# Causal attention, then six windowed-attention GEGLU layers over 2048 tokens

A Trainium2 kernel in raw Bass, and a series of changes to it. Each change is traced through the code, then its result is given.

The kernel runs one causal attention stage with 16 heads of width 8, and then six layers of windowed attention with a gated feed-forward, mostly in one SBUF arena that the second stage lays out afresh. In the second stage `flat` walks 16 tiles of 128 tokens per layer on every engine but the sync engine, which has its own loop over the tiles, with the work of earlier tiles interleaved in each trip. TensorE writes the eight PSUM banks, ScalarE and VectorE read them back, GpSimd builds the rotary `table`, multiplies by sines, passes key halos and scales `prob`, and the sync engine moves data and weights. Only counted semaphores order the engines, most waits of the second stage being set from the tile index or a helper count such as `passes(t, l)`. `kT` holds two halves by tile parity, and columns 0 to 31 of each half are for the last 32 keys of the tile before.

## The inputs

The reference program's inputs, by name, type and shape:

~~~text
L0_attn_x: float32 [1, 2048, 128]
L0_attn_Wq: float32 [128, 128]
L0_attn_bq: float32 [128]
L0_attn_Wk: float32 [128, 128]
L0_attn_bk: float32 [128]
L0_attn_Wv: float32 [128, 128]
L0_attn_bv: float32 [128]
L0_attn_Wo: float32 [128, 128]
L0_attn_bo: float32 [128]
L0_ffn_Wqkv: float32 [6, 128, 3072]
L0_ffn_q_scale: float32 [6, 64]
L0_ffn_k_scale: float32 [6, 64]
L0_ffn_Wo: float32 [6, 1024, 128]
L0_ffn_ln_g: float32 [6, 128]
L0_ffn_ln_b: float32 [6, 128]
L0_ffn_W1: float32 [6, 128, 682]
L0_ffn_b1: float32 [6, 682]
L0_ffn_W2: float32 [6, 341, 128]
L0_ffn_b2: float32 [6, 128]
~~~

## The kernel

This version passes the check below. Parts that the changes do not touch are left out, as marked.

~~~python
from contextlib import ExitStack
import numpy as np
import concourse.bass as bass
from concourse import mybir
F32 = mybir.dt.float32
BF16 = mybir.dt.bfloat16
ALU = mybir.AluOpType
ACT = mybir.ActivationFunctionType
AX = mybir.AxisListType
P = 128
T, C = 2048, 128
NT = T // P
EPS = 1e-5
H1, D1 = 16, 8
HG, NHG = 4, 4
NPAIR = 9
ROWS = NPAIR * D1
QC = 512
NQC = T // QC
SCALE1 = 1.0 / float(np.sqrt(np.float32(D1)))
L, H, DH, W = 6, 16, 64, 32
INNER = H * DH
FF = int(C * 4 * 2 / 3)
WPT = P // W
NTILE = L * NT
PHASES = 4
QK_SCALE = 8.0
NEG = -3.0e38
# ... lines 29 to 100 left out
def build(nc, a, out):
    steps, pieces, order = schedule()
    NS = len(steps)
    NPC = len(pieces)
    nc.disable_value_cache = True
    with ExitStack() as ctx:
        def sb(name, shape, dt=F32):
            return ctx.enter_context(nc.sbuf_tensor(name, shape, dt))
        def sem(name):
            return ctx.enter_context(nc.semaphore(name))
        bank = ctx.enter_context(nc.psum_tensor("bank", [P, 8, 512], F32))
        qk_parts = nc.dram_tensor("qk_parts", (2, 3, P, T), BF16, kind="Internal").ap()
        max_parts = nc.dram_tensor("max_parts", (NHG, 3, HG * NT, P), BF16, kind="Internal").ap()
# ... lines 114 to 129 left out
        back = sb("back", [P, P])
        centre = sb("centre", [P, P])
        mean = sb("mean", [P, 1])
        one = sb("one", [P, 1])
        pattern = sb("pattern", [P, 2 * W], BF16)
        pattern8 = sb("pattern8", [P, 8, 2 * W], BF16)
        select = sb("select", [P, 2, P], BF16)
        arena = sb("arena", [P, 30976])
        used = [0]
        def part(*shape, dt=F32):
            size = int(np.prod(shape)) // (2 if dt == BF16 else 1)
            v = arena[:, used[0]:used[0] + size]
            used[0] += size
            assert used[0] <= 30976, used
            if dt != F32:
                v = v.bitcast(dt)
            if len(shape) == 1:
                return v
            names = "abcdef"[:len(shape)]
            return v.rearrange(f"p ({' '.join(names)}) -> p {' '.join(names)}",
                               **{n: d for n, d in zip(names[1:], shape[1:])})
        qst = part(2, HG, T, dt=BF16)
        kst = part(2, HG, T, dt=BF16)
        ring = part(8, QC)
        _ = part(QC, 4)
        used[0] -= 4 * QC
        o_sb = part(QC)
        vaug = part(NT, H1, D1 + 1)
        vcur = part(NT, HG, D1 + 1)
        pmax = part(HG * NT, 2)
        negm = part(P)
        mrest = part(P)
        mpart = part(3, P, dt=BF16)
        trik = part(QC, dt=BF16)
        triq = part(P, dt=BF16)
        rden = part(HG * NQC)
        xn = arena[:, 4096:6144].rearrange("p (t c) -> p t c", t=NT)
        xnT = arena[:, 6144:8192]
        raw = arena[:, 12288:14336]
        parts_q, parts_k = ([arena[:, o + 1024 * i:o + 1024 * (i + 1)].bitcast(BF16) for i in range(3)]
                            for o in (14336, 17408))
        z = arena[:, 0:2048].rearrange("p (t c) -> p t c", t=NT)
        zsq = arena[:, 2048:4096].rearrange("p (t c) -> p t c", t=NT)
        y1T = arena[:, 4096:6144]
        stage_1 = used[0]
        table = part(PHASES, L, 2, 2, DH)
        used[0] = 0
        qkn = part(2, H, DH)
        rots = part(2, H, DH)
        sq = part(2 * H * DH)
        resid = part(T + 1)
        mid = part(T + 1)
        part(2)
        qT = part(8, P)
        kT = part(2, 8, W + P)
        vv = part(2, WPT, 8, DH)
        prob = part(8, 2, 2 * W)
        probT = part(8, P)
        attT = part(8, P)
        ss = part(2 * H)
        rt = part(2 * H)
        rn = part(2 * H)
        eps = part(1)
        smax, ssum, rsum = part(H), part(H), part(H)
        xc, rstd, dev = part(P), part(1), part(2)[:, 0:1]
        xsq, xcg, xn2 = (part(P) for _ in range(3))
        gg = part(3, P)
        hT = part(3, P)
        assert used[0] <= stage_1
        w_in = sb("w_in", [P, 4, C])
        b_qk = sb("b_qk", [P, 2])
        b_vo = sb("b_vo", [P, 2, C])
        a_ready = sem("a_ready")
        all_done = sem("all_done")
        attT_read = sem("attT_read")
        back_read = sem("back_read")
        back_ready = sem("back_ready")
        bias_in = sem("bias_in")
        const_in = sem("const_in")
        den_ready = sem("den_ready")
        dev_ready = sem("dev_ready")
        exp_done = sem("exp_done")
        gate_ready = sem("gate_ready")
        gelu_ready = sem("gelu_ready")
        hT_ready = sem("hT_ready")
        ident_in = sem("ident_in")
        identb_ready = sem("identb_ready")
        kT_read = sem("kT_read")
        kT_ready = sem("kT_ready")
        k_cos = sem("k_cos")
        k_norm = sem("k_norm")
        k_passed = sem("k_passed")
        k_proj = sem("k_proj")
        k_rot = sem("k_rot")
        k_sin = sem("k_sin")
        k_sq = sem("k_sq")
        k_ss = sem("k_ss")
        last_read = sem("last_read")
        last_ready = sem("last_ready")
        ln_ready = sem("ln_ready")
        max_in = sem("max_in")
        max_out = sem("max_out")
        max_step = sem("max_step")
        mpart_ready = sem("mpart_ready")
        negmT_ready = sem("negmT_ready")
        negm_ready = sem("negm_ready")
        oT_read = sem("oT_read")
        oT_ready = sem("oT_ready")
        o_read = sem("o_read")
        ones_in = sem("ones_in")
        out_done = sem("out_done")
        pT_read = sem("pT_read")
        pT_ready = sem("pT_ready")
        parts_out = sem("parts_out")
        parts_ready = sem("parts_ready")
        pattern_ready = sem("pattern_ready")
        piece_read = sem("piece_read")
        piece_ready = sem("piece_ready")
        prob_ready = sem("prob_ready")
        pv_done = sem("pv_done")
        pv_ready = sem("pv_ready")
        qT_read = sem("qT_read")
        qT_ready = sem("qT_ready")
        q_cos = sem("q_cos")
        q_norm = sem("q_norm")
        q_proj = sem("q_proj")
        q_rot = sem("q_rot")
# ... lines 257 to 275 left out
        ss_ready = sem("ss_ready")
        stack_clear = sem("stack_clear")
        stack_in = sem("stack_in")
        sumsq_ready = sem("sumsq_ready")
# ... lines 280 to 284 left out
        v_ready = sem("v_ready")
        var_ready = sem("var_ready")
        vaug_ready = sem("vaug_ready")
        vcur_ready = sem("vcur_ready")
# ... lines 289 to 313 left out
        NCONST = 12
        NSTACK = 19
        block = ctx.enter_context(nc.Block())
        def weights_qk(sp, l):
            for h in range(2):
                sp.dma_start(wqk[:, INNER * h:INNER * (h + 1)],
                             a["L0_ffn_Wqkv"][l, :, INNER * h:INNER * (h + 1)]).then_inc(wqk_loaded, 16)
        def weights_v(sp, l):
            sp.dma_start(wv[:, :], a["L0_ffn_Wqkv"][l, :, 2 * INNER:3 * INNER]).then_inc(wv_loaded, 16)
        def weights_o(sp, l):
            sp.dma_start(wo[:, :, :], a["L0_ffn_Wo"][l].rearrange("(k p) n -> p k n", p=P)).then_inc(wo_loaded, 16)
        def weights_1(sp, l):
            sp.dma_start(w1[:, :], a["L0_ffn_W1"][l]).then_inc(w1_loaded, 16)
        def weights_2(sp, l):
            sp.dma_start(w2[:, 0:2], a["L0_ffn_W2"][l, 0:2 * P].rearrange("(k p) n -> p k n", p=P)).then_inc(w2_loaded, 16)
            sp.dma_start(w2[0:FF - 2 * P, 2], a["L0_ffn_W2"][l, 2 * P:FF]).then_inc(w2_loaded, 16)
        def biases(sp):
            with nc.allow_non_contiguous_dma(reason="biases by partition, once"):
                for i in range(2):
                    for c in range(3):
                        m = min(P, FF - P * c)
                        src = a["L0_ffn_b1"][:, FF * i + P * c:FF * i + P * c + m].rearrange("l p -> p l")
                        sp.dma_start(b1[0:m, :, i, c], src).then_inc(bias_in, 16)
                sp.dma_start(b2[:, :], a["L0_ffn_b2"].rearrange("l c -> c l")).then_inc(bias_in, 16)
        def wait(eng, what, value):
            if not isinstance(value, int) or value > 0:
                eng.wait_ge(what, value)
        def on(n, lag):
            return not isinstance(n, int) or 0 <= n - lag < NTILE
        def at(t, l, lag):
            return (t - lag) % NT, l - (1 if t < lag else 0)
        def flat(eng, it):
            for n in range(NT):
                it(n, n, 0)
            with eng.Fori(1, L) as l:
                for t in range(NT):
                    it(NT * l + t, t, l)
            for t in range(4):
                it(NTILE + t, t, L)
        def tab(l, t, s, cs):
            return table[:, t % PHASES, bass.ds(l, 1), s, cs, :]
        def turned_back(t):
            return t > 0 and t % PHASES == 0
        def passes(t, l):
            full = NT - NT // PHASES
            return full * l + sum(i % PHASES != 0 for i in range(t))
        def returns(t, l):
            full = NT // PHASES - 1
            return full * l + sum(turned_back(i) for i in range(t))
        def first_query(qc, kt):
            return P * max(0, kt - QC // P * qc) if qc else 0
        @block.sync
        def _(sp):
# ... lines 367 to 378 left out
            def stack(g, slot):
                for i in range(3):
                    for j in range(3):
                        r = (3 * i + j) * D1
                        for s, n, dst in ((0, i, qst), (1, j, kst)):
                            src = qk_parts[s, n].rearrange("(g h d) t -> d g h t", g=NHG, h=HG)[:, bass.ds(g, 1)]
                            sp.dma_start(dst[r:r + D1, bass.ds(slot, 1)], src).then_inc(stack_in, 16)
                sp.dma_start(qst[ROWS:ROWS + 3, bass.ds(slot, 1)],
                             a["c_zeros"].rearrange("r (s h t) -> r s h t", s=1, h=HG)).then_inc(stack_in, 16)
            def maxima(g, slot):
                sp.wait_ge(mpart_ready, g + 1)
                sp.dma_start(max_parts[bass.ds(g, 1)].rearrange("g i m q -> m (g i) q"),
                             mpart[0:HG * NT]).then_inc(max_out, 16)
                sp.wait_ge(max_out, 16 * (g + 1))
                sp.dma_start(qst[ROWS:ROWS + 3, bass.ds(slot, 1)],
                             max_parts[bass.ds(g, 1)].rearrange("g i (h t) q -> i g h (t q)", h=HG)).then_inc(max_in, 16)
            for s in range(2):
                sp.wait_ge(stack_clear, 2 * (s + 1))
                sp.dma_start(kst[ROWS:ROWS + 3, s], a["c_ones"].rearrange("r (h t) -> r h t", h=HG)).then_inc(ones_in, 16)
                stack(s, s)
# ... lines 399 to 406 left out
            maxima(0, 0)
            with sp.Fori(1, NHG - 1) as g:
                maxima(g, g % 2)
                sp.wait_ge(pv_done, NS * g)
                stack(g + 1, (g + 1) % 2)
            maxima(NHG - 1, (NHG - 1) % 2)
            def copied(n, m):
                par = n % 2
                wait(sp, v_read, 2 * n + m + 1)
                for odd in range(2):
                    r = DH * odd
                    sp.dma_start(vv[r:r + W, par, 2 * m], vv[r:r + W, par, 2 * m + 1]).then_inc(v_copied, 16)
                    if m == 0:
                        sp.dma_start(vv[r + W:r + 2 * W, par, 2], vv[r + W:r + 2 * W, par, 1]).then_inc(v_copied, 16)
            def passed(n):
                wait(sp, pv_ready, n)
                wait(sp, v_passed, 32 * n)
                for odd in range(2):
                    r = DH * odd + W
                    sp.dma_start(vv[r:r + W, 1 - n % 2, 0], vv[r:r + W, n % 2, 3]).then_inc(v_passed, 16)
            def ends_layer(m):
                return m >= 0 and m % NT == NT - 1 and m // NT + 1 < L
            for n in range(NTILE):
                if ends_layer(n - 2):
                    sp.wait_ge(wo_ready, n - 1)
                    weights_o(sp, (n - 2) // NT + 1)
                if ends_layer(n):
                    sp.wait_ge(k_proj, n + 1)
                    weights_qk(sp, n // NT + 1)
                if ends_layer(n - 3):
                    sp.wait_ge(w2_ready, n - 2)
                    weights_2(sp, (n - 3) // NT + 1)
                wait(sp, v_copied, 96 * n)
                copied(n, 0)
                copied(n, 1)
                if ends_layer(n):
                    sp.wait_ge(v_proj, 2 * (n + 1))
                    weights_v(sp, n // NT + 1)
                passed(n)
                if ends_layer(n - 2):
                    sp.wait_ge(gate_ready, n - 1)
                    weights_1(sp, (n - 2) // NT + 1)
            sp.wait_ge(all_done, 1)
            sp.dma_start(out.rearrange("b (t p) c -> p (b t) c", p=P), x[:, :, :]).then_inc(out_done, 16)
            sp.wait_ge(out_done, 16)
        @block.gpsimd
        def _(gp):
            gp.dma_start(ident[:, :], a["c_ident"]).then_inc(ident_in, 16)
            for dst, n in ((rot[:, :, :], "rot"), (back[:, :], "back"), (centre[:, :], "centre"), (mean[:, :], "mean"),
                           (pattern[:, :], "pattern"), (select[:, :, :], "select"),
                           (trik, "tri_k"), (triq, "tri_q")):
                gp.dma_start(dst, a[f"c_{n}"]).then_inc(const_in, 16)
            with nc.allow_non_contiguous_dma(reason="a column a layer"):
                gp.dma_start(ln_g[:, :], a["L0_ffn_ln_g"].rearrange("l c -> c l")).then_inc(const_in, 16)
                gp.dma_start(ln_b[:, :], a["L0_ffn_ln_b"].rearrange("l c -> c l")).then_inc(const_in, 16)
            for i, n in enumerate(("q_scale", "k_scale")):
                gp.dma_start(qks[:, i], a[f"L0_ffn_{n}"].partition_broadcast(P)).then_inc(const_in, 16)
            gp.memset(arena[64:P, 0:4096], 0.0).then_inc(stack_clear, 1)
            gp.memset(arena[64:P, 8192:12288], 0.0).then_inc(stack_clear, 1)
            gp.wait_ge(parts_out, 96)
            gp.wait_ge(v_ready, 4)
            gp.memset(arena[64:P, 4096:8192], 0.0).then_inc(stack_clear, 1)
            gp.memset(arena[64:P, 12288:16384], 0.0).then_inc(stack_clear, 1)
            gp.wait_ge(stack_clear, 4)
            gp.memset(one[:, :], 1.0).then_inc(stack_clear, 1)
            gp.wait_ge(const_in, 16 * NCONST)
            gp.wait_ge(stack_clear, 5)
            half = DH // 2
            for ph in range(PHASES):
                for s in range(2):
                    for cs, o, i, m in ((0, 0, 0, DH), (1, 0, half, half), (1, half, 0, half)):
                        gp.tensor_tensor(table[:, ph, :, s, cs, i:i + m], qks[:, s, :, i:i + m],
                                         rot[:, ph, 2 * s + cs:2 * s + cs + 1, o:o + m].to_broadcast([P, L, m]),
                                         ALU.mult).then_inc(table_ready, 1)
            gp.wait_ge(table_ready, 6 * PHASES)
            def it(n, t, l):
                def sine(s, normed, rotated, done):
                    wait(gp, rotated, n)
                    gp.wait_ge(normed, n + 1)
                    gp.tensor_tensor(rots[:, s], qkn[:, s], tab(l, t, s, 1).to_broadcast([P, H, DH]), ALU.mult).then_inc(done, 1)
                if on(n, 0):
                    sine(1, k_norm, k_rot, k_sin)
                    sine(0, q_norm, q_rot, q_sin)
                if on(n, 0) and t % PHASES:
                    gp.wait_ge(kT_read, 2 * n)
                    wait(gp, s_ready, n - 1)
                    last = kT[:, 1 - t % 2, :, P:P + W]
                    gp.tensor_tensor(kT[:, t % 2, :, 0:W], last, one[:, :].unsqueeze(2).to_broadcast([P, 8, W]), ALU.mult).then_inc(k_passed, 1)
                if on(n, 0):
                    gp.wait_ge(s_rsum, n + 1)
                    gp.tensor_tensor(prob, prob, rsum.rearrange("p (h k) -> p k h", h=2).unsqueeze(3).to_broadcast([P, 8, 2, 2 * W]),
                                     ALU.mult).then_inc(prob_ready, 1)
            flat(gp, it)
        @block.scalar
        def _(act):
            def norm_sqrt(i):
                act.wait_ge(sumsq_ready, i + 1)
                act.activation(stat[:, 5, :], stat[:, 4, :], ACT.Sqrt).then_inc(sqrt_ready, 1)
            norm_sqrt(0)
            for b in range(4):
                act.wait_ge(xnT_ready, b + 1)
                act.activation(xnT[:, 512 * b:512 * b + 512], bank[:, b, :], ACT.Copy).then_inc(xnT_read, 1)
            act.wait_ge(w_in_in, 128)
            for s in range(2):
                if s:
                    act.wait_ge(parts_ready, 3)
                for b in range(4):
                    act.wait_ge(qk_ready, 4 * s + b + 1)
                    act.activation(raw[:, 512 * b:512 * b + 512], bank[:, (4 - 4 * s) + b, :], ACT.Identity,
                                   bias=b_qk[:, s:s + 1]).then_inc(qk_read, 1)
            def exps(k):
                for s, (qc, kt) in enumerate(steps):
                    lo = first_query(qc, kt)
                    for h in range(HG):
                        u = HG * s + h
                        act.wait_ge(score_ready, HG * NS * k + u + 1)
                        if h == 0:
                            act.wait_ge(pv_done, NS * k + (s - 1 if s >= 2 else 0))
                        act.activation(ring[:, u % 8, lo:QC], bank[:, 4 + u % 3, lo:QC], ACT.Exp,
                                       scale=SCALE1).then_inc(exp_done, 1)
            exps(0)
            with act.Fori(1, NHG) as k:
                exps(k)
            for b in range(4):
                act.wait_ge(yT_ready, b + 1)
                act.activation(y1T[:, 512 * b:512 * b + 512], bank[:, b, :], ACT.Copy).then_inc(yT_read, 1)
            norm_sqrt(1)
            norm_sqrt(2)
            act.wait_ge(resid_zero, 1)
            for b in range(4):
                act.wait_ge(xT_ready, b + 1)
                act.activation(resid[0:64, 512 * b:512 * b + 512], bank[0:64, b, :], ACT.Copy).then_inc(resid_ready, 1)
                act.activation(resid[64:P, 512 * b + 1:512 * b + 513], bank[64:P, b, :], ACT.Copy).then_inc(resid_ready, 1)
            act.wait_ge(bias_in, 16 * 7)
            def it(n, t, l):
                def squares(s, projected, rotated, done):
                    act.wait_ge(projected, n + 1)
                    wait(act, rotated, n)
                    act.activation(sq[:, H * DH * s:H * DH * (s + 1)],
                                   bank[:, 2 * s:2 * s + 2, :].rearrange("p b n -> p (b n)"), ACT.Square).then_inc(done, 1)
                def values(m):
                    act.wait_ge(v_proj, 2 * n + m + 1)
                    wait(act, pv_ready, n - 1)
                    wait(act, v_copied, 96 * (n - 1))
                    wait(act, v_passed, 32 * (n - 1))
                    act.activation(vv[:, t % 2, 2 * m + 1], bank[:, 7, :].rearrange("p (k d) -> p k d", k=8),
                                   ACT.Copy).then_inc(v_read, 1)
                def turned(s, b, dst, ready, done):
                    act.wait_ge(ready, 2 * n + 2 - b)
                    act.activation(dst, bank[:, 2 * s + b, :].rearrange("p (k t) -> p k t", k=4), ACT.Copy).then_inc(done, 1)
                def turned_prob(i):
                    act.wait_ge(pT_ready, 2 * (n - 1) + 2 - i)
                    wait(act, pv_ready, n - 1)
                    act.activation(probT[:, 4 * i:4 * i + 4, :], bank[:, 4 + i, :].rearrange("p (k t) -> p k t", k=4),
                                   ACT.Copy).then_inc(pT_read, 1)
                if on(n, 0):
                    squares(0, q_proj, q_rot, q_sq)
                if on(n, 1):
                    act.wait_ge(s_sub, n)
                    act.activation(prob[:, :, :, :], prob[:, :, :, :], ACT.Exp).then_inc(s_exp, 1)
                if on(n, 0):
                    squares(1, k_proj, k_rot, k_sq)
                    act.wait_ge(ss_ready, n + 1)
                    wait(act, rn_ready, n)
                    act.activation(rt[:, :], ss[:, :], ACT.Sqrt).then_inc(rt_ready, 1)
                    values(0)
                if on(n, 2):
                    k = n - 2
                    act.wait_ge(xc_ready, k + 1)
                    wait(act, var_ready, k)
                    act.activation(xsq[:, :], bank[:, 6, 0:P], ACT.Square).then_inc(xsq_ready, 1)
                    wait(act, xg_ready, k)
                    act.activation(xc[:, :], bank[:, 6, 0:P], ACT.Copy).then_inc(xc_read, 1)
                if on(n, 1):
                    turned_prob(1)
                if on(n, 0) and turned_back(t):
                    act.wait_ge(back_ready, returns(t, l) + 1)
                    if on(n, 2):
                        act.wait_ge(var_ready, n - 1)
                    wait(act, s_ready, n - 1)
                    act.activation(kT[:, t % 2, :, 0:W], bank[:, 6, P:P + 8 * W].rearrange("p (k t) -> p k t", k=8),
                                   ACT.Copy).then_inc(back_read, 1)
                if on(n, 2):
                    act.wait_ge(var_ready, n - 1)
                    wait(act, rstd_ready, n - 2)
                    act.activation(dev[:, :], bank[:, 6, 3 * P:3 * P + 1], ACT.Sqrt, bias=eps[:, 0:1]).then_inc(dev_ready, 1)
                if on(n, 1):
                    turned_prob(0)
                if on(n, 0):
                    values(1)
                if on(n, 1):
                    act.wait_ge(pv_ready, n)
                    wait(act, wo_ready, n - 1)
                    for i in (1, 0):
                        act.activation(attT[:, 4 * i:4 * i + 4, :], bank[:, 4 + i, :].rearrange("p (k t) -> p k t", k=4),
                                       ACT.Copy).then_inc(attT_read, 1)
                if on(n, 2):
                    act.wait_ge(gate_ready, n - 1)
                    wait(act, hT_ready, 3 * (n - 2))
                    for c in range(3):
                        m = min(P, FF - P * c)
                        act.activation(gg[0:m, c, :], bank[0:m, 7, P * c:P * c + P], ACT.Gelu,
                                       bias=b1[0:m, bass.ds(at(t, l, 2)[1], 1), 1, c]).then_inc(gelu_ready, 1)
                if on(n, 0):
                    wait(act, s_ready, n - 1)
                    wait(act, k_passed, passes(t, l))
                    turned(1, 1, kT[:, t % 2, 4:8, W:W + P], kT_ready, kT_read)
                    turned(1, 0, kT[:, t % 2, 0:4, W:W + P], kT_ready, kT_read)
                    wait(act, s_ready, n)
                    turned(0, 1, qT[:, 4:8, :], qT_ready, qT_read)
                    turned(0, 0, qT[:, 0:4, :], qT_ready, qT_read)
            flat(act, it)
            for b in range(4):
                act.wait_ge(last_ready, b + 1)
                i, h = b // 2, b % 2
                act.activation(x[:, 8 * i:8 * i + 8, 64 * h:64 * h + 64], bank[:, 2 * h + i, :].rearrange("p (t c) -> p t c", t=8),
                               ACT.Copy).then_inc(last_read, 1)
            norm_sqrt(3)
        @block.tensor
        def _(pe):
            mm = pe.matmul
            pe.wait_ge(ident_in, 16)
            for t in range(NT):
                if t == 0:
                    pe.wait_ge(xn_ready, 1)
                last = pe.transpose(bank[:, t // 4, P * (t % 4):P * (t % 4) + P], xn[:, t, :], ident[:, :])
                if t % 4 == 3:
                    last.then_inc(xnT_ready, 1)
            pe.wait_ge(w_in_in, 128)
            for s in range(2):
                for b in range(4):
                    pe.wait_ge(xnT_read, b + 1)
                    mm(bank[:, 4 - 4 * s + b, :], w_in[:, s, :], xnT[:, 512 * b:512 * b + 512],
                       start=True, stop=True).then_inc(qk_ready, 1)
            for t in range(NT):
                pe.wait_ge(qk_read, t // 4 + 1)
                last = mm(bank[:, 4 + t // 4, P * (t % 4):P * (t % 4) + P], xnT[:, P * t:P * t + P], w_in[:, 2, :],
                          start=True, stop=True)
                if t % 4 == 3:
                    last.then_inc(v_ready, 1)
            def scores_for_max(k, slot, i):
                h, t, c = pieces[i]
                pe.wait_ge(piece_read, NPC * k + (i - 1 if i >= 2 else 0))
                if i == 0:
                    pe.wait_ge(mpart_ready, k)
                keys = P * (t + 1)
                lo, hi = 1024 * c, min(keys, 1024 * (c + 1))
                for j in range(lo, hi, 512):
                    n = min(512, hi - j)
                    b = 2 * (i % 2) + (j - lo) // 512
                    diagonal = j + n == keys
                    last = mm(bank[:, b, 0:n], qst[:, bass.ds(slot, 1), h, P * t:P * t + P],
                              kst[:, bass.ds(slot, 1), h, j:j + n], start=True, stop=True)
                    if diagonal:
                        last = mm(bank[:, b, n - P:n], identb[:, :], triq, start=False, stop=True, skip_group_check=True)
                last.then_inc(piece_ready, 1)
            def turn_maxima(k):
                pe.wait_ge(negm_ready, k + 1)
                pe.transpose(bank[:, 0, 0:P], negm, ident[:, :]).then_inc(negmT_ready, 1)
# ... lines 666 to 681 left out
            def values(k, s):
                qc, kt = steps[s]
                lo = first_query(qc, kt)
                pe.wait_ge(exp_done, HG * NS * k + HG * (s + 1))
                if s == 0:
                    pe.wait_ge(vcur_ready, k + 1)
                if kt == 0:
                    pe.wait_ge(oT_read, NQC * k + qc)
                for h in range(HG):
                    last = mm(bank[32 * h:32 * h + D1 + 1, 7, lo:QC], vcur[:, kt, h, :], ring[:, (HG * s + h) % 8, lo:QC],
                              start=kt == 0, stop=True, skip_group_check=True)
                last.then_inc(pv_done, 1)
            def turn_output(k, qc):
                pe.wait_ge(o_read, NQC * k + qc + 1)
                for i in range(4):
                    last = pe.transpose(bank[:, 7, P * i:P * i + P], o_sb[:, P * i:P * i + P], ident[:, :])
                last.then_inc(oT_ready, 1)
# ... lines 699 to 715 left out
            pe.wait_ge(vaug_ready, 5)
            pe.wait_ge(const_in, 16 * NCONST)
            pe.wait_ge(ones_in, 16)
            pe.wait_ge(stack_in, 16 * NSTACK)
# ... lines 720 to 745 left out
            def it(n, t, l):
                own = slice(P * t, P * t + P)
                def project(b, done):
                    last = mm(bank[:, b, :], resid[:, own], wqk[:, 512 * b:512 * b + 512], start=True, stop=True)
                    if b % 2 == 0:
                        last.then_inc(done, 1)
                def turn(s, b, done):
                    for i in range(4 * b, 4 * b + 4):
                        src = qkn[:, s, 2 * i:2 * i + 2, :].rearrange("p h d -> p (h d)")
                        last = pe.transpose(bank[:, 2 * s + b, P * (i % 4):P * (i % 4) + P], src, ident[:, :])
                    last.then_inc(done, 1)
                def value_projection(m):
                    wv2 = wv[:, :].rearrange("p (k h d) -> p k h d", h=2, d=DH)
                    keys = resid[:, P * t + 2 * W * m:P * t + 2 * W * m + 2 * W]
                    for odd in range(2):
                        last = mm(bank[DH * odd:DH * odd + DH, 7, :], keys, wv2[:, :, odd, :], start=True, stop=True)
                    last.then_inc(v_proj, 1)
                def project_output(half):
                    for i in range(4 * half, 4 * half + 4):
                        last = mm(bank[:, 2, 0:P], wo[:, i, :], attT[:, i, :], start=i == 0, stop=i == 7, skip_group_check=True)
                    if half:
                        last.then_inc(wo_ready, 1)
# ... lines 768 to 810 left out
                if on(n, 0) and turned_back(t):
                    mm(bank[:, 6, P:P + 8 * W], back[:, :], kT[:, 1 - t % 2, :, P:P + W], start=True, stop=True).then_inc(back_ready, 1)
                if on(n, 2):
                    mm(bank[:, 6, 3 * P:3 * P + 1], xsq[:, :], mean[:, :], start=True, stop=True).then_inc(var_ready, 1)
                if on(n, 0):
                    pe.wait_ge(v_read, 2 * n + 1)
# ... lines 817 to 821 left out
                if on(n, 2):
                    if on(n, 0) and turned_back(t):
                        pe.wait_ge(back_read, returns(t, l) + 1)
                    pe.wait_ge(rstd_ready, n - 1)
                    pe.transpose(bank[:, 6, 0:P], rstd.to_broadcast([P, P]), ident[:, :]).then_inc(rb_ready, 1)
                if on(n, 1):
                    par = (t + 1) % 2
# ... lines 829 to 846 left out
                if on(n, 0):
# ... lines 848 to 858 left out
                    if t % PHASES:
                        pe.wait_ge(k_passed, passes(t, l) + 1)
                if on(n, 1):
                    pe.wait_ge(attT_read, 2 * n)
                    pe.wait_ge(wo_loaded, 16 * (at(t, l, 1)[1] + 1))
                    project_output(0)
                if on(n, 0):
                    k5 = kT[:, t % 2].rearrange("p k (w c) -> p k w c", c=W)
                    for i in range(8):
                        for j in range(WPT):
# ... lines 869 to 885 left out
        def _(ve):
            count = [0]
            def step(ins):
                count[0] += 1
                ins.then_inc(vec_step, 1)
                ve.wait_ge(vec_step, count[0])
            def over(s, n):
                return stat[:, s, :].unsqueeze(2).to_broadcast([P, NT, n])
            def norm(i, src, dst, work):
                step(ve.tensor_reduce(stat[:, 0, :], src, AX.X, ALU.add))
                step(ve.tensor_scalar(stat[:, 1, :], stat[:, 0, :], -1.0 / C, None, ALU.mult))
                step(ve.tensor_tensor(dst, src, over(1, C), ALU.add))
                step(ve.tensor_tensor(work, dst, dst, ALU.mult))
                step(ve.tensor_reduce(stat[:, 3, :], work, AX.X, ALU.add))
                ve.tensor_scalar(stat[:, 4, :], stat[:, 3, :], 1.0 / C, EPS, ALU.mult, ALU.add).then_inc(sumsq_ready, 1)
                ve.wait_ge(sqrt_ready, i + 1)
                step(ve.reciprocal(stat[:, 4, :], stat[:, 5, :]))
            ve.wait_ge(x_in, 16)
            norm(0, x[:, :, :], xn, raw.rearrange("p (t c) -> p t c", t=NT))
            ve.tensor_tensor(xn, xn, over(4, C), ALU.mult).then_inc(xn_ready, 1)
            ve.wait_ge(ident_in, 16)
            ve.tensor_copy(identb[:, :], ident[:, :]).then_inc(identb_ready, 1)
            step(ve.memset(vaug[:, :, :, D1:D1 + 1], 1.0))
            step(ve.memset(pmax, NEG))
            step(ve.memset(negm, 0.0))
            ve.wait_ge(const_in, 16 * NCONST)
            ve.tensor_copy(pattern8[:, :, :], pattern[:, :].unsqueeze(1).to_broadcast([P, 8, 2 * W])).then_inc(pattern_ready, 1)
            for s, p3 in ((0, parts_q), (1, parts_k)):
                ve.wait_ge(qk_read, 4 * (s + 1))
# ... lines 915 to 920 left out
            for b in range(4):
                ve.wait_ge(v_ready, b + 1)
                bias = b_vo[:, 0:1, :].rearrange("p o (h d) -> p o h d", h=H1).to_broadcast([P, 4, H1, D1])
                ve.tensor_tensor(vaug[:, 4 * b:4 * b + 4, :, 0:D1],
                                 bank[:, 4 + b, :].rearrange("p (t h d) -> p t h d", t=4, h=H1), bias, ALU.add).then_inc(vaug_ready, 1)
# ... lines 926 to 928 left out
            def max_piece(k, i):
                h, t, c = pieces[i]
                n = min(P * (t + 1) - 1024 * c, 1024)
                ve.wait_ge(piece_ready, NPC * k + i + 1)
                src = bank[:, 2 * (i % 2):2 * (i % 2) + 2, :].rearrange("p b n -> p (b n)")[:, 0:n]
                ve.tensor_reduce(pmax[:, h * NT + t, c:c + 1], src, AX.X, ALU.max).then_inc(piece_read, 1)
            def split_maxima(k):
# ... lines 936 to 938 left out
                ve.wait_ge(max_step, 5 * k + 1)
                ve.tensor_scalar(m, m, -1.0, None, ALU.mult).then_inc(negm_ready, 1)
                ve.wait_ge(negmT_ready, k + 1)
                ve.wait_ge(max_out, 16 * k)
# ... lines 943 to 952 left out
            def group(k, more):
                ve.wait_ge(pv_done, NS * k)
                ve.tensor_copy(vcur, vaug[:, :, bass.ds(HG * k, HG), :]).then_inc(vcur_ready, 1)
                for what, *i in order:
# ... lines 957 to 962 left out
                    elif what == "out":
# ... lines 964 to 970 left out
                        dst = y[:, 4 * qc:4 * qc + 4, bass.ds(k, 1), :, :].rearrange("p t g h d -> p t (g h) d")
                        ve.tensor_tensor(dst, o[:, :, :, 0:D1], r.to_broadcast([P, 4, HG, D1]), ALU.mult).then_inc(oT_read, 1)
                    elif what == "max" and more:
                        max_piece(k + 1, i[0])
# ... lines 975 to 983 left out
            for b in range(4):
                ve.wait_ge(z_ready, b + 1)
                ve.tensor_tensor(z[:, 4 * b:4 * b + 4, :], bank[:, 4 + b, :].rearrange("p (t c) -> p t c", t=4),
                                 b_vo[:, 1:2, :].to_broadcast([P, 4, C]), ALU.add).then_inc(z_read, 1)
            ve.wait_ge(z_read, 4)
            norm(1, z, z, zsq)
            step(ve.tensor_tensor(z, z, over(4, C), ALU.mult))
            step(ve.tensor_tensor(kept[:, :, :], x[:, :, :], z, ALU.add))
            norm(2, kept[:, :, :], x[:, :, :], zsq)
            for t in range(NT):
                ve.tensor_scalar(x[:, t, :], x[:, t, :], stat[:, 4, t:t + 1], None, ALU.mult).then_inc(x_norm, 1)
            ve.wait_ge(x_norm, NT)
            ve.wait_ge(table_ready, 6 * PHASES)
            step(ve.memset(kT, 0.0))
            step(ve.memset(vv, 0.0))
            step(ve.memset(mid[:, 0:1], 0.0))
            step(ve.memset(eps, EPS))
            ve.memset(resid[64:P, 0:1], 0.0).then_inc(resid_zero, 1)
            ve.wait_ge(resid_zero, 1)
# ... lines 1003 to 1005 left out
            def by_head(v):
                return v.rearrange("p (h k) -> p h k", h=2)
            def it(n, t, l):
                def sum_squares(s, squared, done):
                    ve.wait_ge(squared, n + 1)
                    wait(ve, rt_ready, n)
                    ve.tensor_reduce(ss[:, H * s:H * s + H], sq4[:, s], AX.X, ALU.add).then_inc(done, 1)
                def normalised(s, turned, done):
                    wait(ve, turned, 2 * n)
                    ve.tensor_tensor(qkn[:, s], bank[:, 2 * s:2 * s + 2, :].rearrange("p b (h d) -> p (b h) d", d=DH),
                                     rn[:, H * s:H * s + H].unsqueeze(2).to_broadcast([P, H, DH]), ALU.mult).then_inc(done, 1)
                def cosine(s, normed, done):
                    ve.wait_ge(normed, n + 1)
                    ve.tensor_tensor(sq4[:, s], qkn[:, s], tab(l, t, s, 0).to_broadcast([P, H, DH]), ALU.mult).then_inc(done, 1)
                def rotated(s, cosined, sined, done):
                    ve.wait_ge(cosined, n + 1)
                    ve.wait_ge(sined, n + 1)
                    halves = lambda v: v.rearrange("p h (u f) -> p h u f", u=2)
                    ve.tensor_tensor(halves(qkn[:, s]), halves(sq4[:, s]), halves(rots[:, s])[:, :, ::-1, :], ALU.add).then_inc(done, 1)
                if on(n, 1):
# ... lines 1026 to 1028 left out
                    wait(ve, pT_ready, 2 * (n - 1))
                    ve.tensor_tensor(p4, s4, by_head(smax).unsqueeze(3).to_broadcast([P, 2, 8, 2 * W]), ALU.subtract).then_inc(s_sub, 1)
                if on(n, 2):
                    c = P * at(t, l, 2)[0]
# ... lines 1033 to 1071 left out
                if on(n, 2):
# ... lines 1073 to 1076 left out
                    ve.scalar_tensor_tensor(out=xcg[:, :], in0=bank[:, 6, 0:P], scalar=ln_g[:, ln], in1=xc[:, :],
                                            op0=ALU.mult, op1=ALU.mult).then_inc(xg_ready, 1)
                    ve.wait_ge(xg_ready, g + 1)
                    wait(ve, gate_ready, g)
# ... lines 1081 to 1085 left out
                if on(n, 2):
# ... lines 1087 to 1089 left out
                    for c in range(3):
                        m = min(P, FF - P * c)
                        ve.wait_ge(gelu_ready, 3 * g + c + 1)
                        ve.scalar_tensor_tensor(out=hT[0:m, c, :], in0=bank[0:m, 6, P * c:P * c + P],
                                                scalar=b1[0:m, bass.ds(at(t, l, 2)[1], 1), 0, c], in1=gg[0:m, c, :],
                                                op0=ALU.add, op1=ALU.mult).then_inc(hT_ready, 1)
            ve.wait_ge(bias_in, 16 * 7)
            flat(ve, it)
            ve.wait_ge(last_read, 4)
            norm(3, x[:, :, :], z, zsq)
            step(ve.tensor_tensor(z, z, over(4, C), ALU.mult))
            ve.tensor_tensor(x[:, :, :], kept[:, :, :], z, ALU.add).then_inc(all_done, 1)
_INS = ["L0_attn_x"] + [f"L0_attn_{k}{n}" for n in "qkvo" for k in "Wb"] + [
    f"L0_ffn_{n}" for n in ("Wqkv", "q_scale", "k_scale", "Wo", "ln_g", "ln_b", "W1", "b1", "W2", "b2")]
def kernel(**inputs):
# ... lines 1105 to 1109 left out
    for name, v in data.items():
        arrays[f"in_{name}"] = v
        aps[name] = nc.dram_tensor(f"in_{name}", v.shape, mybir.dt.from_np(v.dtype), kind="ExternalInput").ap()
        if v.dtype == np.uint16:
            aps[name] = aps[name].bitcast(BF16)
    out = nc.dram_tensor("out_0", (1, T, C), F32, kind="ExternalOutput").ap()
# ... lines 1116 to 1119 left out
~~~

## The check

Each version is built for the chip and then run in the instruction-level simulator with its race detector on. The run must end, and the outputs must be finite and agree with the reference within bounds. A version can fail by a data race (a PSUM bank conflict among them), a semaphore race, a deadlock, NaN or inf, wrong values, a read of memory that it has not written, or a refusal by the build. The simulator fills memory that was never written with NaN and refuses most reads of bytes that still belong to an earlier tile.

## Change 1, to the kernel above

~~~diff
--- before.py
+++ after.py
@@ -190,6 +190,7 @@
         rt = part(2 * H)
         rn = part(2 * H)
         eps = part(1)
+        fetch = part(3)
         smax, ssum, rsum = part(H), part(H), part(H)
         xc, rstd, dev = part(P), part(1), part(2)[:, 0:1]
         xsq, xcg, xn2 = (part(P) for _ in range(3))
@@ -490,8 +491,7 @@
                 if on(n, 0) and t % PHASES:
                     gp.wait_ge(kT_read, 2 * n)
                     wait(gp, s_ready, n - 1)
-                    last = kT[:, 1 - t % 2, :, P:P + W]
-                    gp.tensor_tensor(kT[:, t % 2, :, 0:W], last, one[:, :].unsqueeze(2).to_broadcast([P, 8, W]), ALU.mult).then_inc(k_passed, 1)
+                    gp.tensor_copy(kT[:, t % 2, :, 0:W], kT[:, 1 - t % 2, :, P:P + W]).then_inc(k_passed, 1)
                 if on(n, 0):
                     gp.wait_ge(s_rsum, n + 1)
                     gp.tensor_tensor(prob, prob, rsum.rearrange("p (h k) -> p k h", h=2).unsqueeze(3).to_broadcast([P, 8, 2, 2 * W]),
@@ -559,6 +559,8 @@
                     wait(act, pv_ready, n - 1)
                     act.activation(probT[:, 4 * i:4 * i + 4, :], bank[:, 4 + i, :].rearrange("p (k t) -> p k t", k=4),
                                    ACT.Copy).then_inc(pT_read, 1)
+                if on(n, 1):
+                    act.activation(fetch[:, 0:1], eps[:, 0:1], ACT.Exp)
                 if on(n, 0):
                     squares(0, q_proj, q_rot, q_sq)
                 if on(n, 1):
@@ -566,6 +568,7 @@
                     act.activation(prob[:, :, :, :], prob[:, :, :, :], ACT.Exp).then_inc(s_exp, 1)
                 if on(n, 0):
                     squares(1, k_proj, k_rot, k_sq)
+                    act.activation(fetch[:, 1:2], eps[:, 0:1], ACT.Sqrt)
                     act.wait_ge(ss_ready, n + 1)
                     wait(act, rn_ready, n)
                     act.activation(rt[:, :], ss[:, :], ACT.Sqrt).then_inc(rt_ready, 1)
@@ -594,6 +597,8 @@
                     turned_prob(0)
                 if on(n, 0):
                     values(1)
+                if on(n, 2):
+                    act.activation(fetch[:, 2:3], eps[:, 0:1], ACT.Gelu)
                 if on(n, 1):
                     act.wait_ge(pv_ready, n)
                     wait(act, wo_ready, n - 1)
~~~

The change adds a three-column arena buffer `fetch`, has the scalar engine write it with Exp, Sqrt and Gelu activations of `eps`, and passes the `kT` halo by `gp.tensor_copy` instead of a multiply by `one`. Two things are to be checked: whether the `fetch` activations touch only bytes that are free and an `eps` already written, and whether `kT_read` and `s_ready` order the copy's accesses to `kT`.

After `part(3)`, `eps` is arena column 21092 and `fetch` is 21093 to 21095. The later parts move up by 3 and end at 22427, under `stage_1` = 24784. These columns belonged to `vaug`, read by `ve.tensor_copy(vcur, ...)`, for which TensorE waits through `vcur_ready`; the stage that uses `fetch` starts from that attention's output. VectorE completes `step(ve.memset(eps, EPS))` before it raises `resid_zero`, and ScalarE passes `act.wait_ge(resid_zero, 1)` before `flat(act, it)`. The three activations are the only uses of `fetch`, and each column gets the same value on every trip. So the bytes are free and `eps` is written.

ScalarE's two `turned(1, ...)` calls raise `kT_read` twice a tile, so `2 * n` covers tile n-1, whose columns `P:P + W` are the source. The destination half was used by tile n-2, and `s_ready` at n-1 is the count under which ScalarE rewrites that half too. TensorE waits for `k_passed` at `passes(t, l) + 1` before its scores, and ScalarE at `passes(t, l)` before it overwrites the source. Both ends of the copy are ordered.

Verdict: it passes the check.

Result: the version passed the check.

## Change 2, on top of change 1

~~~diff
--- before.py
+++ after.py
@@ -491,7 +491,8 @@
                 if on(n, 0) and t % PHASES:
                     gp.wait_ge(kT_read, 2 * n)
                     wait(gp, s_ready, n - 1)
-                    gp.tensor_copy(kT[:, t % 2, :, 0:W], kT[:, 1 - t % 2, :, P:P + W]).then_inc(k_passed, 1)
+                    last = kT[:, 1 - t % 2, :, P:P + W]
+                    gp.tensor_tensor(kT[:, t % 2, :, 0:W], last, one[:, :].unsqueeze(2).to_broadcast([P, 8, W]), ALU.mult).then_inc(k_passed, 1)
                 if on(n, 0):
                     gp.wait_ge(s_rsum, n + 1)
                     gp.tensor_tensor(prob, prob, rsum.rearrange("p (h k) -> p k h", h=2).unsqueeze(3).to_broadcast([P, 8, 2, 2 * W]),
~~~

The change passes the `kT` halo on gpsimd by a `tensor_tensor` multiply with the broadcast `one` in place of `tensor_copy`. Two things are to be checked: whether `one` holds 1.0 on every partition, with its write waited for, before the multiply reads it, and whether `kT_read` and `s_ready` still cover the multiply's read and write of `kT` before `k_passed` is raised.

`one` is `sb("one", [P, 1])`, a tensor of its own outside the arena, and `gp.memset(one[:, :], 1.0)` writes all 128 partitions. `stack_clear` gets four increments from the arena memsets and a fifth from this one. `gp.wait_ge(stack_clear, 5)` stands on the same queue before the table and `flat(gp, it)`, so the column is 1.0 and landed; no printed line writes it again. The multiply reads it broadcast to `[P, 8, W]`, and an fp32 product with 1.0 is the key itself.

Take tile 5 of layer 0. The wait is `kT_read` at 10, two increments for each of tiles 0 to 4, so half 0 holds tile 4 complete. `s_ready` at 4 stands for tiles 0 to 3, and tile 3 was the last to use columns 0 to 31 of half 1, the destination. The multiply raises `k_passed` on its own completion, the fourth after t = 1, 2 and 3. TensorE waits for `passes(5, 0) + 1` = 4, and ScalarE waits for `passes(6, 0)` = 4 before tile 6 rewrites half 0. Read and write are both covered.

Verdict: it passes the check.

Result: the version passed the check.

## Change 3, on top of change 2

~~~diff
--- before.py
+++ after.py
@@ -468,7 +468,6 @@
             gp.wait_ge(v_ready, 4)
             gp.memset(arena[64:P, 4096:8192], 0.0).then_inc(stack_clear, 1)
             gp.memset(arena[64:P, 12288:16384], 0.0).then_inc(stack_clear, 1)
-            gp.wait_ge(stack_clear, 4)
             gp.memset(one[:, :], 1.0).then_inc(stack_clear, 1)
             gp.wait_ge(const_in, 16 * NCONST)
             gp.wait_ge(stack_clear, 5)
~~~

The change removes the gpsimd wait for `stack_clear` at 4, so the memset of `one` follows the arena memsets without a wait. Two things are to be checked: whether the sync engine's waits on `stack_clear` at 2 and 4 still imply that the arena memsets they stand for have landed, and whether the wait at 5 still orders `one` before its first read.

`stack_clear` gets five increments, in queue order four arena memsets and then `one`. Each Q7 core takes its instructions in FIFO order, and an instruction completes only when all eight cores are done, so the fifth increment cannot replace one of the first four. The sync engine's waits at 2 and 4 keep their meaning. `gp.wait_ge(stack_clear, 5)` still precedes the table and `flat(gp, it)`, so `one` is written before its first read.

What decides is the pair of memsets that are now neighbours. `gp.memset(arena[64:P, 12288:16384], 0.0)` covers 64 partitions, shared out 16 to a core from its first, so core 0 writes partitions 64 to 79, 4096 columns each. `gp.memset(one[:, :], 1.0)` covers 128 partitions, so there core 4 writes 64 to 79. The Trainium skill's GPSIMD Engine Reference says consecutive Pool instructions are no barrier between cores: a core starts the next one when its own share is done. Core 4 has no share of the arena memset and can start `one` while core 0 is still writing. Two cores can then write the same 16 partitions together, unordered, although their bytes differ.

Verdict: it fails with a data race.

Result: the version failed with a data race.

~~~text
RaceCondition: Serialization hazard (Pool instruction with Q7 core 0 writing SBUF partitions 64-79 then Pool instruction with Q7 core 4 writing SBUF partitions 64-79): the earlier instruction is Pool instruction #21 and engine Pool is only synchronized with Pool instructions through #4 when the current instruction issues; two Q7 cores both reading, or both writing, the same 16 SBUF partitions at the same time can corrupt data and hang the Pool engine (seen on trn2 hardware). Make the Pool engine wait for the earlier instruction's completion before it issues the current one.
Earlier instruction:
I-1891 :  PL Memset out=[dt.float32@arena_set+1994752:[[30976, 64], [1, 4096]]] mode=Const constant=0  update:S[stack_clear]++1
Current instruction:
[cut]
~~~

## Change 4, to the kernel above

~~~diff
--- before.py
+++ after.py
@@ -581,8 +581,6 @@
                     turned_prob(1)
                 if on(n, 0) and turned_back(t):
                     act.wait_ge(back_ready, returns(t, l) + 1)
-                    if on(n, 2):
-                        act.wait_ge(var_ready, n - 1)
                     wait(act, s_ready, n - 1)
                     act.activation(kT[:, t % 2, :, 0:W], bank[:, 6, P:P + 8 * W].rearrange("p (k t) -> p k t", k=8),
                                    ACT.Copy).then_inc(back_read, 1)
~~~

The change removes the scalar engine's wait on `var_ready` before it copies the turned-back halo from bank 6 into `kT`. Two things are to be checked: whether that read of bank 6 is kept apart from the tensor engine's `xsq` by `mean` matmul into the same bank, and whether `back_ready` and `s_ready` alone order the halo's production and the overwrite of `kT`.

On TensorE two printed lines follow each other with no wait between them: the `back[:, :]` matmul into `bank[:, 6, P:P + 8 * W]`, which raises `back_ready`, and then, for `on(n, 2)`, the `xsq` by `mean` matmul into `bank[:, 6, 3 * P:3 * P + 1]`. The first trip with both is n = t = 4. ScalarE passes `back_ready` at `returns(4, 0) + 1` = 1 and `s_ready` at 3, and then reads columns 128 to 383 of bank 6. `back_ready` marks the completion of the first matmul only, so the second may be writing column 384 of the same bank meanwhile. ScalarE's next `act.wait_ge(var_ready, n - 1)` stands after the read. The Trainium skill's PSUM page counts a TensorE write and a ScalarE read of one bank and quadrant as a collision even at disjoint columns, and both use 128 partitions.

The halo's production is ordered, since the increment sits on the matmul that makes it. The overwrite of `kT[:, 0, :, 0:W]` is ordered too, since `s_ready` at 3 stands for tiles 0 to 2. Neither orders the `mean` matmul, so the two accesses to bank 6 race.

Verdict: it fails with a data race.

Result: the version failed with a data race.

~~~text
PsumBankConflict: PSUM bank conflict (core 0): Activation READ(bank) and the earlier PE WRITE(bank) both use PSUM bank 6, partitions 0-31, and nothing orders them: the earlier instruction is PE instruction #3229 and engine Activation is only synchronized with PE instructions through #3228. Two engines may not access one 2048-byte PSUM bank within the same 32-partition quadrant at the same time, reads included and whether or not their bytes overlap (here partitions 0-127 on PE and 0-127 on Activation): the bank is one single-ported RAM per partition and the hardware does not arbitrate. On trn2 the NEFF runs to completion and NRT reports TRAINIUM_NC_ERROR_TYPE_PSUM_COLLISION (NRT_EXEC_COMPLETED_WITH_ERR, code 1004), a colliding read can return corrupted data and a colliding Activation or DVE write is mostly dropped; measured for every pairing of a PE write, an Activation read or write and a DVE read or write in one block, clean across quadrants and across banks. Order the two with a semaphore wait, or put them on different banks. (neuron-cc's scheduler fences such pairs, in a pass concourse does not run; Tile serializes the accesses to each PSUM bank.)
[cut]
~~~

## Change 5, to the kernel above

~~~diff
--- before.py
+++ after.py
@@ -490,8 +490,7 @@
                 if on(n, 0) and t % PHASES:
                     gp.wait_ge(kT_read, 2 * n)
                     wait(gp, s_ready, n - 1)
-                    last = kT[:, 1 - t % 2, :, P:P + W]
-                    gp.tensor_tensor(kT[:, t % 2, :, 0:W], last, one[:, :].unsqueeze(2).to_broadcast([P, 8, W]), ALU.mult).then_inc(k_passed, 1)
+                    gp.tensor_copy(kT[:, t % 2, :, 0:W], kT[:, 1 - t % 2, :, P:P + W]).then_inc(k_passed, 1)
                 if on(n, 0):
                     gp.wait_ge(s_rsum, n + 1)
                     gp.tensor_tensor(prob, prob, rsum.rearrange("p (h k) -> p k h", h=2).unsqueeze(3).to_broadcast([P, 8, 2, 2 * W]),
~~~

The change passes the `kT` halo on gpsimd by `tensor_copy` in place of a `tensor_tensor` multiply with the broadcast `one`. Two things are to be checked: whether `kT_read` and `s_ready` order the copy after the source columns are written and after the destination columns are last read, and whether the copy delivers the same values over the same `kT` access patterns before `k_passed` rises.

Take tile 3 of layer 0. The source is `kT[:, 0, :, P:P + W]`, written for tile 2 by ScalarE's two `turned(1, ...)` calls, each raising `kT_read` once. `gp.wait_ge(kT_read, 2 * n)` asks for 6, two increments for each of tiles 0 to 2, so all eight rows are written. The destination is `kT[:, 1, :, 0:W]`, last used by tile 1. `wait(gp, s_ready, n - 1)` asks for 2, which stands for tiles 0 and 1. So the copy runs after the source's write and after the destination's last read.

Both operands have shape `[P, 8, W]`, 256 fp32 values per partition at a row pitch of 160 columns, and they lie in different halves. The multiply produced key times 1.0, which is the key; `tensor_copy`, an operation the GPSIMD page lists, moves the same fp32 values. `k_passed` is raised on the copy's completion, its third increment after t = 1 and 2. TensorE's wait of `passes(3, 0) + 1` = 3 and ScalarE's of `passes(4, 0)` = 3 before tile 4 rewrites half 0 both match. Values and counts are unchanged.

Verdict: it passes the check.

Result: the version passed the check.

## Change 6, on top of change 2

~~~diff
--- before.py
+++ after.py
@@ -468,10 +468,8 @@
             gp.wait_ge(v_ready, 4)
             gp.memset(arena[64:P, 4096:8192], 0.0).then_inc(stack_clear, 1)
             gp.memset(arena[64:P, 12288:16384], 0.0).then_inc(stack_clear, 1)
+            gp.wait_ge(const_in, 16 * NCONST)
             gp.wait_ge(stack_clear, 4)
-            gp.memset(one[:, :], 1.0).then_inc(stack_clear, 1)
-            gp.wait_ge(const_in, 16 * NCONST)
-            gp.wait_ge(stack_clear, 5)
             half = DH // 2
             for ph in range(PHASES):
                 for s in range(2):
~~~

The change removes the gpsimd memset of `one` and the wait for `stack_clear` at 5, and moves the `const_in` wait ahead of the wait for `stack_clear` at 4. Two things are to be checked: whether the remaining waits cover the inputs from which `table` is built, and whether every buffer that the `kT` halo multiply reads, `one` included, has been written before it runs.

The table is the product of `qks` and `rot`. GpSimd's constant DMAs are eight from the list, two for `ln_g` and `ln_b` and two for `qks`, twelve in all, and `gp.wait_ge(const_in, 16 * NCONST)` asks for all twelve. The four arena memsets raise `stack_clear` to 4 and the remaining wait asks for 4, so it passes and they have landed. Both waits precede the first table multiply, so swapping them changes nothing there and the table's inputs are covered.

The halo multiply reads two buffers. `last` is `kT[:, 1 - t % 2, :, P:P + W]`, written by ScalarE and covered by `kT_read` at `2 * n`. The other is `one`, declared `sb("one", [P, 1])` outside the arena; the deleted `gp.memset(one[:, :], 1.0)` was its only writer, and no DMA in the constant list fills it. The first tile with `t % PHASES` nonzero is n = 1, where the multiply waits for `kT_read` at 2 and `s_ready` is not waited for. It then reads all 128 partitions of `one`, none of them ever written, so the halo keys are scaled by memory without a value.

Verdict: it reads memory that it has not written, or goes out of bounds.

Result: the version read memory that it had not written, or went out of bounds.

~~~text
RuntimeError: Attempt to read data for sbuf tensor one (id: 25) accessed memory that's uninitialized
~~~
